# Re-ordering the drain of the attention rounds against the routing logits: projection waits, three logit banks, top-two in three parts, filler matmuls

A Trainium2 kernel in raw Bass, reviewed for correctness before it was run.

## The reference

~~~python
import numpy as np
import jax
import jax.numpy as jnp
def _softmax(x, axis=-1):
    return jax.nn.softmax(x, axis=axis)
def _gelu(x):
    return jax.nn.gelu(x, approximate=True)
def _silu(x):
    return jax.nn.silu(x)
def _sigmoid(x):
    return jax.nn.sigmoid(x)
def _layernorm(x, axis=-1, eps=1e-05):
    m = jnp.mean(x, axis=axis, keepdims=True)
    v = jnp.var(x, axis=axis, keepdims=True)
    return (x - m) / jnp.sqrt(v + eps)
def _scatter_add(tgt, idx, src, axis=0):
    return tgt.at[idx].add(src)
def _segment_sum(src, seg, n):
    return jax.ops.segment_sum(src, seg, n)
kernel_name = 'mk_perceiver_d1_seqx_r4_82156e'
def setup_inputs(seed: int=0):
    np.random.seed(seed)
    _w = jnp.asarray
    def _rec_inputs():
        import jax
        import jax.numpy as jnp
        _rk = jax.random.key(seed)
        x = 0.0002417 + 0.9998 * jax.random.normal(jax.random.fold_in(_rk, 1), (64, 32, 256), jnp.float32)
        _lenS = 32 - jax.random.randint(jax.random.fold_in(_rk, 7), (64,), 0, max(1, 32 // 4) + 1, jnp.int32)
        _lenS2 = 257 - jax.random.randint(jax.random.fold_in(_rk, 8), (64,), 0, max(1, 257 // 4) + 1, jnp.int32)
        _ctx_1024P = jax.random.normal(jax.random.fold_in(_rk, 11), (64, 16, 256), jnp.float32)
        _ctx_1024c = jax.random.dirichlet(jax.random.fold_in(_rk, 511), 0.3 * jnp.ones((16,), jnp.float32), (64, 257))
        _ctx_1024t = jnp.einsum('bsk,bkd->bsd', _ctx_1024c, _ctx_1024P)
        _ctx_1024t = _ctx_1024t * jax.lax.rsqrt(jnp.mean(jnp.square(_ctx_1024t)) + 1e-12) * 0.953939
        ctx_1024 = 7.22013e-05 + 1.00017 * (_ctx_1024t + 0.3 * jax.random.normal(jax.random.fold_in(_rk, 611), (64, 257, 256), jnp.float32))
        return (x, ctx_1024)
    x, ctx_1024 = _rec_inputs()
    def _L0_xattn_setup():
        import jax, jax.numpy as jnp
        import numpy as np
        D_MODEL = 256
        B, S = (4, 512)
        key = jax.random.key(seed)
        ks = jax.random.split(key, 10)
        s = 1.0 / np.sqrt(D_MODEL)
        return {'k': jax.random.normal(ks[0], (B, S, D_MODEL), jnp.float32), 'v': jax.random.normal(ks[1], (B, S, D_MODEL), jnp.float32), 'q': jax.random.normal(ks[2], (B, S, D_MODEL), jnp.float32), 'Wk': jax.random.normal(ks[3], (D_MODEL, D_MODEL), jnp.float32) * s, 'Wv': jax.random.normal(ks[4], (D_MODEL, D_MODEL), jnp.float32) * s, 'bv': jnp.zeros((D_MODEL,), jnp.float32), 'Wq': jax.random.normal(ks[5], (D_MODEL, D_MODEL), jnp.float32) * s, 'bq': jnp.zeros((D_MODEL,), jnp.float32), 'Wo': jax.random.normal(ks[6], (D_MODEL, D_MODEL), jnp.float32) * s, 'bo': jnp.zeros((D_MODEL,), jnp.float32)}
    _L0_xattn_all = _L0_xattn_setup()
    _L0_xattn_in = {k: v for k, v in _L0_xattn_all.items() if k in ('Wk', 'Wv', 'bv', 'Wq', 'bq', 'Wo', 'bo')}
    del _L0_xattn_all
    def _L0_attn_setup():
        import jax, jax.numpy as jnp
        import numpy as np
        B, T, DIM = (2, 256, 256)
        H, D = (16, 64)
        key = jax.random.key(seed)
        k1, k2, k3, k4 = jax.random.split(key, 4)
        s = DIM ** (-0.5)
        return {'x': jax.random.normal(k1, (B, T, DIM), jnp.float32), 'w_qkv': jax.random.normal(k2, (DIM, 3 * H * D), jnp.float32) * s, 'w_gate': jax.random.normal(k3, (DIM, H * D), jnp.float32) * s, 'w_out': jax.random.normal(k4, (H * D, DIM), jnp.float32) * s}
    _L0_attn_all = _L0_attn_setup()
    _L0_attn_in = {k: v for k, v in _L0_attn_all.items() if k in ('w_qkv', 'w_gate', 'w_out')}
    del _L0_attn_all
    def _L0_ffn_setup():
        import jax, jax.numpy as jnp
        import numpy as np
        NUM_EXPERTS = 8
        TOP_K = 2
        DIM = 256
        HIDDEN = 1024
        B, S = (2, 256)
        key = jax.random.key(seed)
        k_x, k_g, k_1, k_2, k_3 = jax.random.split(key, 5)
        s_d = 1.0 / np.sqrt(DIM)
        s_h = 1.0 / np.sqrt(HIDDEN)
        return {'x': jax.random.normal(k_x, (B, S, DIM), dtype=jnp.float32), 'gate_w': jax.random.normal(k_g, (NUM_EXPERTS, DIM), dtype=jnp.float32) * s_d, 'w1': jax.random.normal(k_1, (NUM_EXPERTS, HIDDEN, DIM), dtype=jnp.float32) * s_d, 'w2': jax.random.normal(k_2, (NUM_EXPERTS, DIM, HIDDEN), dtype=jnp.float32) * s_h, 'w3': jax.random.normal(k_3, (NUM_EXPERTS, HIDDEN, DIM), dtype=jnp.float32) * s_d}
    _L0_ffn_all = _L0_ffn_setup()
    _L0_ffn_in = {k: v for k, v in _L0_ffn_all.items() if k in ('gate_w', 'w1', 'w2', 'w3')}
    del _L0_ffn_all
    return {'x': x, 'ctx_1024': ctx_1024, 'L0_xattn_Wk': _L0_xattn_in['Wk'], 'L0_xattn_Wv': _L0_xattn_in['Wv'], 'L0_xattn_bv': _L0_xattn_in['bv'], 'L0_xattn_Wq': _L0_xattn_in['Wq'], 'L0_xattn_bq': _L0_xattn_in['bq'], 'L0_xattn_Wo': _L0_xattn_in['Wo'], 'L0_xattn_bo': _L0_xattn_in['bo'], 'L0_attn_w_qkv': _L0_attn_in['w_qkv'], 'L0_attn_w_gate': _L0_attn_in['w_gate'], 'L0_attn_w_out': _L0_attn_in['w_out'], 'L0_ffn_gate_w': _L0_ffn_in['gate_w'], 'L0_ffn_w1': _L0_ffn_in['w1'], 'L0_ffn_w2': _L0_ffn_in['w2'], 'L0_ffn_w3': _L0_ffn_in['w3']}
def reference(x, ctx_1024, L0_xattn_Wk, L0_xattn_Wv, L0_xattn_bv, L0_xattn_Wq, L0_xattn_bq, L0_xattn_Wo, L0_xattn_bo, L0_attn_w_qkv, L0_attn_w_gate, L0_attn_w_out, L0_ffn_gate_w, L0_ffn_w1, L0_ffn_w2, L0_ffn_w3):
    import jax
    import jax.numpy as jnp
    def _L0_xattn_ref(k, v, q, Wk, Wv, bv, Wq, bq, Wo, bo):
        import jax, jax.numpy as jnp
        import numpy as np
        D_MODEL = 256
        B, S = (4, 512)
        kp = jnp.einsum('bsd,ed->bse', k, Wk)
        vp = jnp.einsum('bsd,ed->bse', v, Wv) + bv
        qp = jnp.einsum('bsd,ed->bse', q, Wq) + bq
        scale = 1.0 / jnp.sqrt(jnp.float32(kp.shape[-1]))
        scores = jnp.einsum('bqd,bkd->bqk', qp, kp) * scale
        probs = jax.nn.softmax(scores, axis=-1)
        ctx = jnp.einsum('bqk,bkd->bqd', probs, vp)
        return jnp.einsum('bqd,ed->bqe', ctx, Wo) + bo
    def _L0_attn_ref(x, w_qkv, w_gate, w_out):
        import jax, jax.numpy as jnp
        import numpy as np
        B, T, DIM = (2, 256, 256)
        H, D = (16, 64)
        b, t, c = x.shape
        qkv = (x @ w_qkv).reshape(b, t, 3, H, D)
        q, k, v = (qkv[:, :, 0], qkv[:, :, 1], qkv[:, :, 2])
        gate = jax.nn.sigmoid((x @ w_gate).reshape(b, t, H, D))
        q = jax.nn.elu(q) + 1.0
        k = jax.nn.elu(k) + 1.0
        k_cum = jnp.cumsum(k, axis=1)
        kv = jnp.cumsum(k[..., None, :] * v[..., :, None], axis=1)
        numerator = jnp.einsum('bthj,bthij->bthi', q, kv)
        denominator = jnp.einsum('bthj,bthj->bth', q, k_cum)
        out = numerator / (denominator[..., None] + 1e-06)
        out = out * gate
        return out.reshape(b, t, H * D) @ w_out
    def _L0_ffn_ref(x, gate_w, w1, w2, w3):
        import jax, jax.numpy as jnp
        import numpy as np
        NUM_EXPERTS = 8
        TOP_K = 2
        DIM = 256
        HIDDEN = 1024
        B, S = (2, 256)
        orig_shape = x.shape
        xt = x.reshape(-1, orig_shape[-1])
        scores = xt @ gate_w.T
        top_vals, top_idx = jax.lax.top_k(scores, TOP_K)
        top_w = jax.nn.softmax(top_vals, axis=-1)
        combine = jnp.einsum('tke,tk->te', jax.nn.one_hot(top_idx, NUM_EXPERTS, dtype=xt.dtype), top_w)
        h = jax.nn.silu(jnp.einsum('td,ehd->eth', xt, w1)) * jnp.einsum('td,ehd->eth', xt, w3)
        ye = jnp.einsum('eth,edh->etd', h, w2)
        y = jnp.einsum('te,etd->td', combine, ye)
        return y.reshape(orig_shape)
    x = x + _L0_xattn_ref(ctx_1024, ctx_1024, _layernorm(x, axis=-1), L0_xattn_Wk, L0_xattn_Wv, L0_xattn_bv, L0_xattn_Wq, L0_xattn_bq, L0_xattn_Wo, L0_xattn_bo)
    x = x + _L0_attn_ref(_layernorm(x, axis=-1), L0_attn_w_qkv, L0_attn_w_gate, L0_attn_w_out)
    x = x + _L0_ffn_ref(_layernorm(x, axis=-1), L0_ffn_gate_w, L0_ffn_w1, L0_ffn_w2, L0_ffn_w3)
    return x
_drawn_inputs = setup_inputs
def setup_inputs(seed=0):
    import zlib
    import numpy as np
    out = dict(_drawn_inputs(seed))
    spreads = {'L0_xattn_bv': (0.0, 0.1), 'L0_xattn_bq': (0.0, 0.1), 'L0_xattn_bo': (0.0, 0.1)}
    factors = {}
    for name, (base, spread) in spreads.items():
        noise = np.random.default_rng([zlib.crc32(name.encode()), seed]).standard_normal(out[name].shape)
        drawn = base * np.exp(spread * noise) if base else spread * noise
        out[name] = jnp.asarray(drawn.astype(out[name].dtype))
    for name, factor in factors.items():
        out[name] = (out[name] * factor).astype(out[name].dtype)
    return out
~~~

## The kernel before

This version passed the check below.

Parts that the change does not touch are left out, as marked.

~~~python
from contextlib import ExitStack
import numpy as np
import concourse.bass as bass
from concourse import mybir
F32 = mybir.dt.float32
F32R = mybir.dt.float32r
I32 = mybir.dt.int32
U32 = mybir.dt.uint32
ALU = mybir.AluOpType
ACT = mybir.ActivationFunctionType
AX = mybir.AxisListType
P = 128
B, T, D = 64, 32, 256
S = 257
DC = D // P
BT = P // T
NT = B // BT
KC = S // P
H, HD = 16, 64
HF = H * HD
FC = HF // P
E, HID = 8, 1024
HC = HID // P
TOP = 2
SLOT_TILES = (TOP * NT * P + E * (P - 1)) // P
SLOTS = SLOT_TILES * P
TW = SLOT_TILES + SLOT_TILES % 2
MAXT = NT
LN_EPS = 1e-5
DEN_EPS = 1e-6
C_ID = 0
C_MASK = C_ID + P
C_TWOS = C_MASK + T
C_LOW = C_TWOS + P
C_ONES = C_LOW + P
C_BATCH = C_ONES + P
C_IOTA = C_BATCH + BT
C_STEP = C_IOTA + E
C_TILE = C_STEP + MAXT
# ... lines 40 to 44 left out
C_END = C_ID2 + TOP * NT
# ... lines 46 to 63 left out
def wait(eng, sem, value):
    if isinstance(value, int) and value <= 0:
        return
    eng.wait_ge(sem, value)
def skewed(eng, step, first, lo, hi, last):
    for t in range(first, lo):
        step(t, t % 2)
# ... lines 71 to 80 left out
def build(nc, ctx, a, out):
    BASE = 16512
    TOP_ADDR = 229344
    EXP_BYTES = 2 * DC * HID * 4
    W13_AT = TOP_ADDR - E * EXP_BYTES
    EARLY = 2
    LATE_AT = W13_AT + EARLY * EXP_BYTES
    slab = ctx.enter_context(nc.sbuf_tensor("slab", [P, (TOP_ADDR - BASE) // 4], F32))
# ... lines 89 to 109 left out
    W_OUT_AT = at["low"]
# ... lines 111 to 118 left out
    SW = 512
    NPIECE = DC * 4 * HF // SW
# ... lines 121 to 128 left out
    NBUF = 3
    def ctx_n(t):
        return ctx_n2[:, t % NBUF] if t % NBUF < 2 else ctx_n1
    ctx_t = place("ctx_t", [P, 2, BT, DC, S])
    ctx_l = place("ctx_l", [BT, NBUF, D])
# ... lines 134 to 154 left out
    zero = place("zero", [P, D])
    assert at["low"] <= W13_AT and at["late"] <= TOP_ADDR - 2 * DC * 4 * HF * 4, (at, W13_AT)
    at["low"], at["late"] = shared, LATE_AT
    neg = place("neg", [P, 2, 512], where="late")
    ex = place("ex", [P, 2, 512], where="late")
    att = place("att", [P, 2, FC, 2, T], where="late")
    den = place("den", [P, 2, FC * 2 * T], where="late")
    w_out_lo = place("w_out_lo", [P, FC, D], F32R, "late")
    goh = place("goh", [P, FC, 2 * P], F32R, "late")
    assert at["late"] <= TOP_ADDR - 2 * DC * 4 * HF * 4
    in_slot = nc.alloc_sbuf_tensor_at("in_slot", [P, NT * TOP, P], F32R, offset=at["low"])
    qT = place("qT", [P, FC, 2 * P])
    kT = place("kT", [P, FC, 2 * P])
    in_tile = nc.alloc_sbuf_tensor_at("in_tile", [P, NT * TOP, TW], F32, offset=at["low"])
    cmp2_at = at["low"] + 4 * NT * TOP * TW
    v_sb = place("v_sb", [P, 2, HF])
    what_id = nc.alloc_sbuf_tensor_at("what_id", [P, NT * TOP, TW], F32R, offset=at["low"])
    what_w = nc.alloc_sbuf_tensor_at("what_w", [P, NT * TOP, 2, TW], F32R, offset=at["low"] + 4 * NT * TOP * TW)
    gol_at = at["low"]
    gol = nc.alloc_sbuf_tensor_at("gol", [P, 2, FC, 2 * P], F32R, offset=at["low"])
    goT = place("goT", [P, 2, FC, 2 * P])
    xT3 = nc.alloc_sbuf_tensor_at("xT3", [P, 2, DC, 2 * P], F32, offset=at["low"])
    apart = nc.alloc_sbuf_tensor_at("apart", [P, 2, 4, P], F32, offset=at["low"])
    xT_hi = place("xT_hi", [P, DC, 2 * P], F32R)
    xT_lo = place("xT_lo", [P, DC, 2 * P], F32R)
    scan = [nc.alloc_sbuf_tensor_at(f"scan{i}", [P, NT + 8, E], F32, offset=at["low"] + i * 4 * (NT + 8) * E) for i in range(2)]
    xn2 = place("xn2", [P, 2, D])
    XN_T = NT - 2 * 2
    xn3_first = nc.alloc_sbuf_tensor_at("xn3_first", [P, XN_T, D], F32, offset=W13_AT)
    xn3_last = nc.alloc_sbuf_tensor_at("xn3_last", [P, NT - XN_T, D], F32, offset=gol_at)
    def xn3(t):
        return xn3_first[:, t, :] if t < XN_T else xn3_last[:, t - XN_T, :]
    def xn3_round(r):
        return xn3_first[:, 2 * r:2 * r + 2, :] if 2 * r < XN_T else xn3_last[:, 2 * r - XN_T:2 * r - XN_T + 2, :]
    PC = 1024
    LATE_T = NT - 4
    ACT_Q = 4
    mean3 = place("mean3", [P, 2])
    dif3 = place("dif3", [P, 2])
    sum3 = place("sum3", [P, 2])
    sq3 = place("sq3", [P, 2])
    rstd3 = place("rstd3", [P, 2])
    sc_at = at["low"]
    sc = place("sc", [P, NT, E])
    m8 = place("m8", [P, NT, 8])
    i8 = place("i8", [P, NT, 8], U32)
    pick_at = at["low"]
    pick = place("pick", [P, NT * TOP])
    chosen = place("chosen", [P, NT * TOP, E])
    both = place("both", [P, NT, E])
    tiles = [place(f"tiles{i}", [P, 4 + E]) for i in range(2)]
    rank = place("rank", [P, NT * TOP])
    lead = place("lead", [P, NT * TOP])
    inf = place("inf", [P, NT * TOP])
    tilef = place("tilef", [P, NT * TOP])
# ... lines 210 to 239 left out
    ps = ctx.enter_context(nc.psum_tensor("ps", [P, 8, 512], F32))
    xn_d = nc.dram_tensor("xn_d", ((NT + 1) * P, D), F32, kind="Internal").ap()
    def sem(name):
        return ctx.enter_context(nc.semaphore(name))
    l_con, l_wqk, l_wx, l_wo, l_z = (sem(n) for n in ("l_con", "l_wqk", "l_wx", "l_wo", "l_z"))
    XQ = 4
    FIRST_LN = (slice(0, NT // XQ), slice(NT // XQ, NT))
    LN2_T = NT // 2
    SECOND_LN = (slice(0, LN2_T), slice(LN2_T, NT))
# ... lines 249 to 255 left out
    (x_ln, x_tr, x_xnT, x_qk, x_qkT, x_sc, x_max, x_nmax, x_exp, x_plast, x_pt, x_pT, x_pv, x_norm, x_ct, x_cT,
     x_out, x_bias, x_x1, x_bn) = (sem("x_" + n) for n in (
         "ln", "tr", "xnT", "qk", "qkT", "sc", "max", "nmax", "exp", "plast", "pt", "pT", "pv", "norm", "ct", "cT",
         "out", "bias", "x1", "bn"))
    (a_ln, a_tr, a_hi, a_lo, a_qk, a_neg, a_e, a_qku, a_gt, a_gtu, a_v, a_vu, a_sc, a_att, a_den, a_de, a_rec, a_norm,
     a_num, a_o, a_y, a_x2, a_bn) = (sem("a_" + n) for n in (
         "ln", "tr", "hi", "lo", "qk", "neg", "e", "qk_used", "gate", "gate_used", "v", "v_used", "sc", "att", "den",
         "de", "rec", "norm", "num", "o", "y", "x2", "bn"))
# ... lines 264 to 277 left out
    def _(sp):
        def weight(buf, name, done):
            sp.dma_start(buf[:, :, :], a[name].rearrange("(c p) n -> p c n", p=P)).then_inc(done, 16)
        def load_x(q):
            ts = slice(q * NT // XQ, (q + 1) * NT // XQ)
            sp.dma_start(x_all[:, ts, :], a["x"][:, ts, :]).then_inc(l_x[q], 16)
        def load_ctxT(t, p):
            sp.dma_start(ctx_t[:, p, :, :, :].rearrange("p b c s -> p (b c s)"), a["ctxT"][t, :, :]).then_inc(l_ctxT[p], 16)
# ... lines 286 to 288 left out
        load_x(0)
        sp.dma_start(con[:, :], a["con"]).then_inc(l_con, 16)
        weight(wv, "Wv", l_wx)
        weight(wo, "WoT", l_wx)
# ... lines 293 to 341 left out
    def _(pool):
# ... lines 343 to 360 left out
        for r in range(NT // 2):
            rows = slice(2 * r * P, (2 * r + 2) * P)
            pool.wait_ge(a_x2, r + 1)
            pool.dma_start(out[rows, :].rearrange("(t p) d -> p t d", p=P), x_all[:, 2 * r:2 * r + 2, :]).then_inc(o_init, 16)
            pool.wait_ge(g_ln, 2 * r + 2)
# ... lines 366 to 390 left out
    def _(pe):
# ... lines 392 to 414 left out
        for ec in range(DC):
            pe.matmul(ps[:, 3, 0:D], bvb[:, ec, :], wo[:, ec, :], start=ec == 0, stop=False)
        pe.matmul(ps[:, 3, 0:D], ones[0:1, :], bor[0:1, :], start=False, stop=True).then_inc(s_mm, 1)
        pe.wait_ge(s_ev, 6)
        def tr(t, p):
# ... lines 420 to 447 left out
        def p_tr(t, p):
# ... lines 449 to 452 left out
            for kc in range(KC):
                pe.transpose(ps[:, 4, kc * P:(kc + 1) * P], prob[:, p, kc * P:(kc + 1) * P], ident)
            pe.transpose(ps[0:BT, 4, KC * P:(KC + 1) * P], p_last[:, p, :], ident).then_inc(x_pt, 1)
        def pv(t, p):
            if not valid(t, NT):
# ... lines 458 to 493 left out
        NR = NT // 2
        def a_trs(r):
            if not valid(r, NR):
                return
            wait(pe, a_ln, 2 * r + 2)
            wait(pe, a_o, 8 * r - 8)
            for dc in range(DC):
                for s in range(2):
                    m = pe.transpose(ps[:, 7 if r else 2, dc * 2 * P + s * P:dc * 2 * P + (s + 1) * P],
                                     xn2[:, s, dc * P:(dc + 1) * P], ident)
            m.then_inc(a_tr, 1)
        def across(bank, f):
            for half in range(2):
                cols = slice(f + half * P, f + (half + 1) * P)
                for dc in range(DC):
                    m = mm3(ps[:, bank, half * 2 * P:(half + 1) * 2 * P], wa_hi[:, dc, cols], wa_lo[:, dc, cols],
                            xT_hi[:, dc, :], xT_lo[:, dc, :], dc == 0, dc == DC - 1)
            return m
        def a_qks(r, ns):
            for n in ns:
                if n < 4:
                    wait(pe, a_vu, 4 * (r - 1) + n + 1)
                else:
                    wait(pe, a_qku, 8 * r + n - 3)
                across(n % 4, (n % 2) * HF + (n // 2) * 2 * P).then_inc(a_qk, 1)
        def a_gates(r, ns=range(4)):
            for n in ns:
                wait(pe, a_qku, 8 * r + n + 5)
                if r == NR - 1 and n == 3:
                    wait(pe, a_vu, 4 * r + 4)
                across(n, 3 * HF + n * 2 * P).then_inc(a_gt, 1)
        def a_values(r, s):
            for j in range(2):
                n = 2 * s + j
                wait(pe, a_qku if r == NR - 1 and n == 3 else a_gtu, 8 * r + 8 if r == NR - 1 and n == 3 else 4 * r + n + 1)
                f = 2 * HF + j * 512
                for dc in range(DC):
# ... lines 531 to 533 left out
        def a_scores(r, s):
            wait(pe, a_qku, 8 * r + 8)
            wait(pe, a_o, 8 * r)
            for c in range(FC):
                for b in range(BT):
                    tok = slice(s * P + b * T, s * P + (b + 1) * T)
                    for h in range(2):
                        rows = slice(h * HD, (h + 1) * HD)
                        m = pe.matmul(ps[b * T:(b + 1) * T, 4 + h, (s * FC + c) * T:(s * FC + c + 1) * T],
                                      kT[rows, c, tok], qT[rows, c, tok], start=True, stop=True,
                                      tile_position=(h * HD, b * T))
            if s == 1:
                m.then_inc(a_sc, 1)
        def a_dens(r):
            wait(pe, a_att, 2 * r + 2)
            for s in range(2):
                pe.matmul(ps[:, 4 + s, :], con[:, C_TWOS:C_TWOS + P], att[:, s, :, :, :].rearrange("p c h t -> p (c h t)"),
                          start=True, stop=True).then_inc(a_den, 1)
        def a_nums(r, s):
            wait(pe, a_norm, 2 * r + s + 1)
            wait(pe, a_x2, r)
            wait(pe, a_vu, 4 * r + 4)
            wait(pe, a_o, 8 * r + 4 * s)
            for c in range(FC):
                for h in range(2):
                    for b in range(BT):
                        rows = slice(b * T, (b + 1) * T)
                        m = pe.matmul(ps[h * HD:(h + 1) * HD, 4 + b, (s * FC + c) * T:(s * FC + c + 1) * T],
                                      v_sb[rows, s, (2 * c + h) * HD:(2 * c + h + 1) * HD], att[rows, s, c, h, :],
                                      start=True, stop=True, tile_position=(b * T, h * HD))
            m.then_inc(a_num, 1)
        def a_proj(r, u, s):
            wait(pe, a_o, 8 * r + 8)
            wait(pe, a_gl, 4 * r + 2 * s + 2)
            wait(pe, a_wr, 4)
            rows = slice(s * P, (s + 1) * P)
            for c in range(FC):
                m = mm3(ps[:, 6, s * D:(s + 1) * D], goh[:, c, rows], gol[:, u, c, rows], w_out_hi[:, c, :], w_out_lo[:, c, :],
                        c == 0, c == FC - 1)
            if s == 1:
                m.then_inc(a_y, 1)
        def astep(r, u):
            before = valid(r - 1, NR)
            if before:
                wait(pe, a_lo, r + 1)
                a_qks(r, range(0, 2))
                a_dens(r - 1)
            a_qks(r, range(2 if before else 6, 8))
            a_gates(r, range(4) if r < NR - 1 else range(3))
            for s in range(2):
                if before:
                    a_nums(r - 1, s)
                a_values(r, s)
            if r == NR - 1:
                a_scores(r, 0)
                a_gates(r, range(3, 4))
                a_scores(r, 1)
                return
            a_trs(r + 1)
            for s in range(2):
                if before:
                    a_proj(r - 1, 1 - u, s)
                a_scores(r, s)
        def g_trs(r):
            wait(pe, g_ln, 2 * r + 2)
            wait(pe, a_gtu, 2 * NT)
            wait(pe, g_xT, r - 1)
            for dc in range(DC):
                for s in range(2):
                    m = pe.transpose(ps[:, r % 2, dc * 2 * P + s * P:dc * 2 * P + (s + 1) * P],
                                     xn3(2 * r + s)[:, dc * P:(dc + 1) * P], ident)
            m.then_inc(g_tr, 1)
        def g_logits(r):
            wait(pe, g_xT, r + 1)
            bank = 2 if 2 * r < LATE_T else 3
            for s in range(2):
                t = 2 * r + s
                for dc in range(DC):
                    m = pe.matmul(ps[:, bank, t * E:(t + 1) * E], xT3[:, r % 2, dc, s * P:(s + 1) * P], gw[:, dc, :],
                                  start=dc == 0, stop=dc == DC - 1)
            m.then_inc(g_mm, 1)
        def ranks():
            pe.wait_ge(r_both, 1)
            pe.matmul(ps[:, 0, 0:NT * E], con[:, C_LOW:C_LOW + P], both[:, :, :].rearrange("p t e -> p (t e)"), start=True, stop=False)
            pe.matmul(ps[:, 0, 0:NT * E], ones, scan[0][:, 7:7 + NT, :].rearrange("p t e -> p (t e)"), start=False, stop=True)
            pe.matmul(ps[:, 1, 0:E], ones, scan[0][:, 7 + NT, :], start=True, stop=True).then_inc(r_rank, 1)
        def drain(r, u):
            a_proj(r - 1, 1 - u, 0)
            a_dens(r)
            a_proj(r - 1, 1 - u, 1)
            g_trs(0)
            g_trs(1)
            g_logits(0)
            a_nums(r, 0)
            g_trs(2)
            g_logits(1)
            g_trs(3)
            g_logits(2)
            a_nums(r, 1)
            g_trs(4)
            g_logits(3)
            g_trs(5)
            g_logits(4)
            a_proj(r, u, 0)
            g_logits(5)
            a_proj(r, u, 1)
            g_trs(6)
            g_logits(6)
            g_trs(7)
            g_logits(7)
            ranks()
        a_trs(0)
        xstep(NT - 1, 1)
        pe.wait_ge(s_split_lo, NPIECE)
        wait(pe, a_lo, 1)
        a_qks(0, range(0, 2))
        xstep(NT, 0)
        a_qks(0, range(2, 4))
        xstep(NT + 1, 1)
        a_qks(0, range(4, 6))
        for r in range(NR):
            astep(r, r % 2)
        drain(NR - 1, (NR - 1) % 2)
        for q in range(TOP * NT // 4):
            if q < TOP * NT // 4 - ACT_Q:
                pe.wait_ge(r_in, q + 1)
            else:
                pe.wait_ge(r_ain, q - (TOP * NT // 4 - ACT_Q) + 1)
            if q % 4 == 0:
                pe.wait_ge(r_id, q // 4 + 1)
            for n in range(4 * q, 4 * q + 4):
                m = pe.matmul(ps[:, 6, 0:TW], in_slot[:, n, :], what_id[:, n, :], start=n == 0, stop=n == TOP * NT - 1)
        m.then_inc(r_rows, 1)
        for q in range(TOP * NT // 4):
            if q % 4 == 0:
                pe.wait_ge(r_what, 2 * (q // 4 + 1))
            for n in range(4 * q, 4 * q + 4):
                m = pe.matmul(ps[:, 7, 0:2 * TW], in_slot[:, n, :], what_w[:, n, :, :].rearrange("p k t -> p (k t)"),
                              start=n == 0, stop=n == TOP * NT - 1)
        m.then_inc(r_tab, 1)
        def xtr(t):
            if not valid(t, SLOT_TILES):
                return
            wait(pe, f_xs, 16 * (t + 1))
            wait(pe, f_xl, t)
            for dc in range(DC):
                m = pe.transpose(ps[:, 6, dc * P:(dc + 1) * P], xs_sb[:, dc * P:(dc + 1) * P], ident)
            m.then_inc(f_xtr, 1)
        def up(t):
            if not valid(t, SLOT_TILES):
                return
            wait(pe, f_xl, t + 1)
            for c in range(4):
                wait(pe, f_silu if c % 2 == 0 else f_h, 2 * t - 1 + c // 2)
                wait(pe, f_ulo, 4 * t + c + 1)
                for dc in range(DC):
                    cols = slice(dc * 512, (dc + 1) * 512)
                    m = mm3(ps[:, c, :], xh[:, dc, :], xl[:, dc, :], w_hi[:, c, cols], w_lo[:, c, cols],
                            dc == 0, dc == DC - 1)
                m.then_inc(f_up, 1)
        def down(t):
# ... lines 695 to 698 left out
            for c in range(HC):
                half_ = c // (HC // 2)
                if c % (HC // 2) == 0:
                    wait(pe, f_dlo, 2 * t + half_ + 1)
                cols = slice(c % (HC // 2) * D, (c % (HC // 2) + 1) * D)
                m = mm3(ps[:, 7, 0:D], hh[:, c, :], hl[:, c, :], w_hi[:, 4 + half_, cols], w_lo[:, 4 + half_, cols],
                        c == 0, c == HC - 1)
                if c % (HC // 2) == HC // 2 - 1:
                    m.then_inc(f_dn, 1)
        def htr(t):
# ... lines 709 to 712 left out
            for c in range(HC):
                m = pe.transpose(ps[:, 4 + c // 4, (c % 4) * P:(c % 4 + 1) * P], h_sb[:, c * P:(c + 1) * P], ident)
            m.then_inc(f_t, 1)
        def fstep(t):
# ... lines 717 to 728 left out
    def _(act):
        def deviation(n, ts, k):
            act.wait_ge(s_var, k + 1)
            act.activation(rstd[n][:, ts], rstd[n][:, ts], ACT.Sqrt, bias=eps[:, 0:1]).then_inc(s_sqrt, 1)
        deviation(0, FIRST_LN[0], 0)
        act.wait_ge(s_mm, 1)
# ... lines 735 to 787 left out
        NR = NT // 2
        def a_hi_ev(r):
# ... lines 790 to 792 left out
            wait(act, a_v, 4 * r)
            act.activation(xT_hi[:, :, :], ps[:, 7 if r else 2, :].rearrange("p (c d) -> p c d", c=DC), ACT.Copy).then_inc(a_hi, 1)
        def elu_parts(r, ns):
            for n in ns:
# ... lines 797 to 804 left out
        def w_out_round():
# ... lines 806 to 808 left out
            for n in range(4):
                act.wait_ge(a_wl, n + 1)
                act.activation(pair(w_out_hi, n), pair(goh, n).bitcast(F32), ACT.Copy).then_inc(a_wr, 1)
        def gated_hi(r, u, s):
            wait(act, a_o, 8 * r + 4 * s + 4)
            wait(act, a_y, r)
            rows = slice(s * P, (s + 1) * P)
            for k in range(2):
                cs = slice(4 * k, 4 * k + 4)
                act.activation(goh[:, cs, rows], goT[:, u, cs, rows], ACT.Copy).then_inc(a_gh, 1)
        def den_ev(r):
            for s in range(2):
                wait(act, a_den, 2 * r + s + 1)
                act.activation(den[:, s, :], ps[:, 4 + s, :], ACT.Identity, bias=con[:, C_EPS2:C_EPS2 + 1]).then_inc(a_de, 1)
        def gates(r, u, ns=range(4)):
            for n in ns:
# ... lines 825 to 828 left out
        def values(r, s):
            for j in range(2):
                wait(act, a_v, 4 * r + 2 * s + j + 1)
                wait(act, a_num, 2 * (r - 1) + s + 1)
                act.activation(v_sb[:, s, j * 512:(j + 1) * 512], ps[:, 2 * s + j, :], ACT.Copy).then_inc(a_vu, 1)
        def g_sqrt(r):
            if not valid(r, NR):
                return
            wait(act, g_var, r + 1)
            act.activation(rstd3[:, :], rstd3[:, :], ACT.Sqrt, bias=eps[:, 0:1]).then_inc(g_sq, 1)
        def g_xT_ev(r):
            wait(act, g_tr, r + 1)
            wait(act, g_mm, r - 1)
            act.activation(xT3[:, r % 2, :, :], ps[:, r % 2, :].rearrange("p (c d) -> p c d", c=DC), ACT.Copy).then_inc(g_xT, 1)
        def astep(r, u):
            before = valid(r - 1, NR)
            if before:
                elu_parts(r, range(0, 2))
                den_ev(r - 1)
            elu_parts(r, range(2 if before else 6, 8))
            gates(r, u, range(4) if r < NR - 1 else range(3))
            for s in range(2):
                if before:
                    gated_hi(r - 1, 1 - u, s)
                values(r, s)
            if r == NR - 1:
                gates(r, u, range(3, 4))
            a_hi_ev(r + 1)
            if r == 0:
                deviation(1, SECOND_LN[1], len(FIRST_LN) + 1)
                w_out_round()
            g_sqrt(r - 2)
        def drain(r, u):
            den_ev(r)
            for k in range(4):
                g_xT_ev(k)
            gated_hi(r, u, 0)
            g_xT_ev(4)
            g_sqrt(r - 1)
            g_xT_ev(5)
            gated_hi(r, u, 1)
            g_xT_ev(6)
            g_sqrt(r)
            g_xT_ev(7)
        def in_slots(qs):
            for k, q in enumerate(qs):
                wait(act, r_ain, k - 1)
                for j in range(4):
                    m = act.activation(apart[:, k % 2, j, :], con[:, C_I128:C_I128 + P], ACT.Abs, scale=-1.0,
                                       bias=inf[:, 4 * q + j:4 * q + j + 1])
                m.then_inc(r_apart, 1)
                act.wait_ge(r_apart, k + 1)
                act.activation(in_slot[:, 4 * q:4 * q + 4, :].rearrange("p n s -> p (n s)"),
                               apart[:, k % 2, :, :].rearrange("p n s -> p (n s)"), ACT.Relu, scale=-1.0, bias=ones[:, 0:1]).then_inc(r_ain, 1)
        a_hi_ev(0)
        xstep(NT - 1, 1)
        elu_parts(0, range(0, 2))
        xstep(NT, 0)
        elu_parts(0, range(2, 6))
        for r in range(NR):
            astep(r, r % 2)
# ... lines 890 to 893 left out
        in_slots(range(TOP * NT // 4 - ACT_Q, TOP * NT // 4))
        def up_hi(t, cs, e):
            if not valid(t, SLOT_TILES):
                return
            for c in cs:
                wait(act, f_up, 4 * (t - 1) + c + 1)
                act.activation(w_hi[:, c, :].rearrange("p (c n) -> p c n", c=DC),
# ... lines 901 to 933 left out
        def expert(t):
            return act.value_load(tile_e[0:1, bass.ds(t, 1)], min_val=0, max_val=E - 1) if valid(t, SLOT_TILES) else None
        def fstep(t):
            e = expert(t + 1)
# ... lines 938 to 958 left out
    def _(dve):
# ... lines 960 to 963 left out
        groups = [0]
        def variance(n, ts, done):
            k = groups[0]
            groups[0] += 1
            even, odd = (lambda m: bn6[n][:, ts, m]), (lambda m: bn6[n][:, ts, 3 + m])
            mean_, rstd_, half_, sq_ = mean[n][:, ts], rstd[n][:, ts], half[:, ts], sq[:, ts]
            dve.wait_ge(done, ts.stop)
            dve.tensor_tensor(mean_, even(1), odd(1), ALU.add).then_inc(s_part, 1)
            dve.tensor_tensor(half_, even(1), odd(1), ALU.subtract).then_inc(s_part, 1)
# ... lines 973 to 980 left out
            dve.tensor_tensor(rstd_, rstd_, sq_, ALU.add).then_inc(s_var, 1)
        def inverse(n, ts, k):
            dve.wait_ge(s_sqrt, k + 1)
            dve.reciprocal(rstd[n][:, ts], rstd[n][:, ts]).then_inc(s_rstd, 1)
            dve.wait_ge(s_rstd, k + 1)
        def normed(dst, t, n, done):
# ... lines 987 to 1000 left out
        NR = NT // 2
# ... lines 1002 to 1092 left out
        def norm_att(r, s):
            wait(dve, a_rec, 4 * r + 2 * s + 2)
            a = att[:, s, :, :, :].rearrange("p c h t -> p (c h t)")
            dve.tensor_tensor(a, a, den[:, s, :], ALU.mult).then_inc(a_norm, 1)
        def gated(r, u, s):
            wait(dve, a_num, 2 * r + s + 1)
            for b in range(BT):
                g = goT[:, u, :, s * P + b * T:s * P + (b + 1) * T]
                num = ps[:, 4 + b, s * FC * T:(s + 1) * FC * T].rearrange("p (c t) -> p c t", t=T)
                dve.scalar_tensor_tensor(g, g, 1.0, num, ALU.add, ALU.mult).then_inc(a_o, 1)
        def pair(t, n):
            return t[:, 2 * n:2 * n + 2, :].rearrange("p c n -> p (c n)")
        def gated_lo(r, u, s):
            rows = slice(s * P, (s + 1) * P)
            for k in range(2):
# ... lines 1108 to 1116 left out
        def x2(r):
            rows = x_all[:, bass.ds(2 * r, 2), :].rearrange("p a d -> p (a d)")
            wait(dve, a_y, r + 1)
            dve.tensor_tensor(rows, ps[:, 6, :], rows, ALU.add).then_inc(a_x2, 1)
        def g_stats(r):
            if not valid(r, NR):
                return
            rows = bn6[2][:, 2 * r:2 * r + 2, :]
            wait(dve, a_x2, r + 1)
            for s in range(2):
                stats_of(2 * r + s, 2, a_bn)
# ... lines 1128 to 1147 left out
        def astep(r, u):
# ... lines 1149 to 1169 left out
            if before:
                for s in range(2):
                    gated(r - 1, 1 - u, s)
                    gated_lo(r - 1, 1 - u, s)
            a_lo_ev(r + 1)
            if r == 0:
                variance(1, SECOND_LN[1], x_bn)
                inverse(1, SECOND_LN[1], len(FIRST_LN) + 1)
                w_out_lows()
            g_stats(r - 2)
            if r == NR - 1:
                return
            g_lns(r - 2)
            if before:
                x2(r - 1)
        steps = [0]
        def link(m):
            steps[0] += 1
            m.then_inc(r_step, 1)
            dve.wait_ge(r_step, steps[0])
        def top_two(part):
            ts = slice(0, LATE_T) if part == 0 else slice(LATE_T, NT)
            n = ts.stop - ts.start
            ns = slice(ts.start * TOP, ts.stop * TOP)
            wait(dve, g_mm, ts.stop // 2)
            dve.tensor_copy(sc[:, ts, :].rearrange("p t e -> p (t e)"), ps[:, 2 + part, ts.start * E:ts.stop * E]).then_inc(g_sc, 1)
            wait(dve, g_sc, part + 1)
            for t in range(ts.start, ts.stop):
                dve.max(m8[:, t, :], sc[:, t, :]).then_inc(g_max, 1)
            wait(dve, g_max, ts.stop)
            for t in range(ts.start, ts.stop):
                dve.max_index(i8[:, t, :], m8[:, t, :], sc[:, t, :]).then_inc(g_idx, 1)
            wait(dve, g_idx, ts.stop)
            link(dve.tensor_copy(pick[:, ns].rearrange("p (t k) -> p t k", k=TOP), i8[:, ts, 0:TOP]))
            link(dve.tensor_tensor(chosen[:, ns, :], pick[:, ns].rearrange("p (n a) -> p n a", a=1).to_broadcast([P, n * TOP, E]),
                                   con[:, C_IOTA:C_IOTA + E].rearrange("p (a e) -> p a e", a=1).to_broadcast([P, n * TOP, E]),
                                   ALU.is_equal))
            by_k = chosen[:, ns, :].rearrange("p (t k) e -> p t k e", k=TOP)
            link(dve.tensor_tensor(both[:, ts, :], by_k[:, :, 0, :], by_k[:, :, 1, :], ALU.add))
        def places():
            dve.wait_ge(r_rank, 1)
            seen = ps[:, 0, 0:NT * E].rearrange("p (t e) -> p t e", e=E)
            by_k = lambda b: b[:, :, :].rearrange("p (t k) e -> p t k e", k=TOP)
            for k in range(TOP):
# ... lines 1214 to 1223 left out
        def in_slots(qs):
            for q in qs:
                dve.tensor_tensor(in_slot[:, 4 * q:4 * q + 4, :],
                                  con[:, C_I128:C_I128 + P].rearrange("p (a s) -> p a s", a=1).to_broadcast([P, 4, P]),
                                  inf[:, 4 * q:4 * q + 4].rearrange("p (n a) -> p n a", a=1).to_broadcast([P, 4, P]),
                                  ALU.is_equal).then_inc(r_in, 1)
        def counts():
            for b in scan:
                link(dve.memset(b[:, 0:8, :], 0.0))
            link(dve.tensor_copy(scan[0][:, 8:8 + LATE_T, :], both[:, 0:LATE_T, :]))
            cur = 0
            for d in (1, 2, 4, 8):
                link(dve.tensor_tensor(scan[1 - cur][:, 8:8 + LATE_T, :], scan[cur][:, 8:8 + LATE_T, :],
                                       scan[cur][:, 8 - d:8 - d + LATE_T, :], ALU.add))
                cur = 1 - cur
            assert cur == 0
            for b in tiles:
                link(dve.memset(b[:, 0:4], 0.0))
        def drain(r, u):
            masks(r)
            g_lns(r - 2)
            recip(r, 0)
            recip(r, 1)
            x2(r - 1)
            norm_att(r, 0)
            recip(r, 2)
            recip(r, 3)
            norm_att(r, 1)
            gated(r, u, 0)
            g_stats(r - 1)
            gated(r, u, 1)
            gated_lo(r, u, 0)
            gated_lo(r, u, 1)
            g_lns(r - 1)
            top_two(0)
            x2(r)
            g_stats(r)
            g_lns(r)
            counts()
        a_lo_ev(0)
        xstep(NT - 1, 1)
        elu(0, 0)
        elu(0, 1)
        xstep(NT, 0)
        elu(0, 2)
        elu(0, 3)
        xstep(NT + 1, 1)
        elu(0, 4)
        elu(0, 5)
        dve.wait_ge(s_split_lo, NPIECE)
        for r in range(NR):
            astep(r, r % 2)
        drain(NR - 1, (NR - 1) % 2)
        def up_lo(t, cs, e):
            if not valid(t, SLOT_TILES):
                return
            for c in cs:
                wait(dve, f_uhi, 4 * t + c + 1)
                dve.tensor_tensor(w_lo[:, c, :].rearrange("p (c n) -> p c n", c=DC),
                                  w13[:, bass.ds(e, 1), c % 2, :, c // 2 * 512:(c // 2 + 1) * 512].rearrange("p a c n -> p (a c) n"),
                                  w_hi[:, c, :].bitcast(F32).rearrange("p (c n) -> p c n", c=DC), ALU.subtract).then_inc(f_ulo, 1)
        def expert(t):
            return dve.value_load(tile_e[0:1, bass.ds(t, 1)], min_val=0, max_val=E - 1) if valid(t, SLOT_TILES) else None
        top_two(1)
        for t in range(LATE_T, NT - 1):
            link(dve.tensor_tensor(scan[0][:, 8 + t, :], scan[0][:, 7 + t, :], both[:, t, :], ALU.add))
        dve.tensor_tensor(scan[0][:, 7 + NT, :], scan[0][:, 6 + NT, :], both[:, NT - 1, :], ALU.add).then_inc(r_both, 1)
        dve.tensor_tensor(dv[:, :], m8[:, :, 1], m8[:, :, 0], ALU.subtract).then_inc(r_d, 1)
        dve.wait_ge(r_e1, 1)
        link(dve.tensor_scalar(e1p[:, :], e1[:, :], 1.0, None, ALU.add))
        link(dve.reciprocal(top_w[:, :, 0], e1p[:, :]))
        link(dve.tensor_tensor(top_w[:, :, 1], e1[:, :], top_w[:, :, 0], ALU.mult))
        flat = top_w[:, :, :].rearrange("p t k -> p (t k)")
        link(dve.tensor_copy(w_h[:, :], flat))
        link(dve.tensor_tensor(w_l[:, :], flat, w_h[:, :].bitcast(F32), ALU.subtract))
        places()
        in_slots(range(TOP * NT // 4 - ACT_Q))
        link(dve.tensor_tensor(cmp[:, :, :], ps[:, 1, 0:E].rearrange("p (e a) -> p e a", a=1).to_broadcast([P, E, MAXT]),
                               con[:, C_STEP:C_STEP + MAXT].rearrange("p (a m) -> p a m", a=1).to_broadcast([P, E, MAXT]),
                               ALU.is_gt))
        link(dve.reduce_sum(tiles[0][:, 4:], cmp[:, :, :], AX.X))
        cur = 0
# ... lines 1306 to 1316 left out
        for h in range(2):
            n = TOP * NT // 2
            ns = slice(h * n, (h + 1) * n)
            link(dve.tensor_tensor(in_tile[:, ns, :], con[:, C_TILE:C_TILE + TW].rearrange("p (a t) -> p a t", a=1).to_broadcast([P, n, TW]),
                                   over_tiles(tilef[:, ns], n), ALU.is_equal))
            dve.tensor_tensor(what_id[:, ns, :], in_tile[:, ns, :], over_tiles(con[:, C_ID2 + h * n:C_ID2 + (h + 1) * n], n), ALU.mult).then_inc(r_id, 1)
        link(dve.tensor_tensor(cmp2[:, :, :], con[:, C_TILE:C_TILE + SLOT_TILES].rearrange("p (t a) -> p t a", a=1).to_broadcast([P, SLOT_TILES, E]),
                               end[:, 4:].rearrange("p (a e) -> p a e", a=1).to_broadcast([P, SLOT_TILES, E]), ALU.is_ge))
        link(dve.reduce_sum(tef[:, :], cmp2[:, :, :], AX.X))
        dve.tensor_scalar(tile_e[:, :], tef[:, :], float(E - 1), None, ALU.min).then_inc(r_map, 1)
        def weight_rows(h):
            n = TOP * NT // 2
            ns = slice(h * n, (h + 1) * n)
            dve.tensor_tensor(what_w[:, ns, 0, :], in_tile[:, ns, :], over_tiles(w_h[:, ns].bitcast(F32), n), ALU.mult).then_inc(r_what, 1)
            dve.tensor_tensor(what_w[:, ns, 1, :], in_tile[:, ns, :], over_tiles(w_l[:, ns].bitcast(F32), n), ALU.mult).then_inc(r_what, 1)
        weight_rows(0)
        dve.wait_ge(r_rows, 1)
        link(dve.tensor_scalar(spare[:, :], ps[:, 6, 0:SLOT_TILES], 0.0, con[:, C_SPARE1:C_SPARE1 + 1], ALU.is_equal, ALU.mult))
        dve.scalar_tensor_tensor(slot_row[:, :], ps[:, 6, 0:SLOT_TILES], -1.0, spare[:, :], ALU.add, ALU.add).then_inc(r_done, 1)
        weight_rows(1)
# ... lines 1337 to 1349 left out
        def times(t, j):
# ... lines 1351 to 1353 left out
            wait(dve, f_silu, 2 * t + j + 1)
            cols = slice(j * 512, (j + 1) * 512)
            dve.tensor_tensor(h_sb[:, cols], h_sb[:, cols], ps[:, 2 * j + 1, :], ALU.mult).then_inc(f_h, 1)
        def x_lo(t):
# ... lines 1358 to 1386 left out
def kernel(x, ctx_1024, L0_xattn_Wk, L0_xattn_Wv, L0_xattn_bv, L0_xattn_Wq, L0_xattn_bq, L0_xattn_Wo, L0_xattn_bo,
# ... lines 1388 to 1411 left out
    for name, value in arrays.items():
        value = np.ascontiguousarray(value)
        ins[f"in_{name}"] = value
        args[name] = nc.dram_tensor(f"in_{name}", value.shape, F32, kind="ExternalInput").ap()
    out = nc.dram_tensor("out_x", ((NT + 1) * P, D), F32, kind="ExternalOutput").ap()
# ... lines 1417 to 1420 left out
~~~

## The change

The change shortens the tail where the last attention round, the third layer norm and the routing logits meet. The logits and the top-two selection are cut into three parts, each in its own PSUM bank, so that VectorE can rank the first twelve tiles while TensorE still works on later ones. The last round's output projection moves ahead of the later logit rounds, and each half of a projection starts as soon as its own half of the gated output is ready. Short runs of unread matmuls in bank 5 keep the PE clock warm around the routing steps.

~~~diff
--- before.py
+++ after.py
@@ -186,9 +186,13 @@
         return xn3_first[:, t, :] if t < XN_T else xn3_last[:, t - XN_T, :]
     def xn3_round(r):
         return xn3_first[:, 2 * r:2 * r + 2, :] if 2 * r < XN_T else xn3_last[:, 2 * r - XN_T:2 * r - XN_T + 2, :]
     PC = 1024
+    PARTS = ((0, 6), (6, NT - 4), (NT - 4, NT))
+    LOGIT_BANK = (2, 3, 4)
     LATE_T = NT - 4
+    def part_of(t):
+        return sum(t >= hi for lo, hi in PARTS)
     ACT_Q = 4
     mean3 = place("mean3", [P, 2])
     dif3 = place("dif3", [P, 2])
     sum3 = place("sum3", [P, 2])
@@ -561,17 +565,18 @@
                         m = pe.matmul(ps[h * HD:(h + 1) * HD, 4 + b, (s * FC + c) * T:(s * FC + c + 1) * T],
                                       v_sb[rows, s, (2 * c + h) * HD:(2 * c + h + 1) * HD], att[rows, s, c, h, :],
                                       start=True, stop=True, tile_position=(b * T, h * HD))
             m.then_inc(a_num, 1)
-        def a_proj(r, u, s):
-            wait(pe, a_o, 8 * r + 8)
+        def a_proj(r, u, s, cs=range(FC)):
+            wait(pe, a_o, 8 * r + 4 * s + 4)
             wait(pe, a_gl, 4 * r + 2 * s + 2)
+            wait(pe, a_x2, r)
             wait(pe, a_wr, 4)
             rows = slice(s * P, (s + 1) * P)
-            for c in range(FC):
+            for c in cs:
                 m = mm3(ps[:, 6, s * D:(s + 1) * D], goh[:, c, rows], gol[:, u, c, rows], w_out_hi[:, c, :], w_out_lo[:, c, :],
                         c == 0, c == FC - 1)
-            if s == 1:
+            if s == 1 and c == FC - 1:
                 m.then_inc(a_y, 1)
         def astep(r, u):
             before = valid(r - 1, NR)
             if before:
@@ -604,45 +609,51 @@
                                      xn3(2 * r + s)[:, dc * P:(dc + 1) * P], ident)
             m.then_inc(g_tr, 1)
         def g_logits(r):
             wait(pe, g_xT, r + 1)
-            bank = 2 if 2 * r < LATE_T else 3
+            bank = LOGIT_BANK[part_of(2 * r)]
             for s in range(2):
                 t = 2 * r + s
                 for dc in range(DC):
                     m = pe.matmul(ps[:, bank, t * E:(t + 1) * E], xT3[:, r % 2, dc, s * P:(s + 1) * P], gw[:, dc, :],
                                   start=dc == 0, stop=dc == DC - 1)
             m.then_inc(g_mm, 1)
+        def warm(n):
+            for _ in range(n):
+                pe.matmul(ps[:, 5, 0:256], ident, con[:, 0:256], start=True, stop=True)
         def ranks():
             pe.wait_ge(r_both, 1)
             pe.matmul(ps[:, 0, 0:NT * E], con[:, C_LOW:C_LOW + P], both[:, :, :].rearrange("p t e -> p (t e)"), start=True, stop=False)
             pe.matmul(ps[:, 0, 0:NT * E], ones, scan[0][:, 7:7 + NT, :].rearrange("p t e -> p (t e)"), start=False, stop=True)
             pe.matmul(ps[:, 1, 0:E], ones, scan[0][:, 7 + NT, :], start=True, stop=True).then_inc(r_rank, 1)
         def drain(r, u):
-            a_proj(r - 1, 1 - u, 0)
+            a_proj(r - 1, 1 - u, 0, range(0, FC // 2))
             a_dens(r)
+            a_proj(r - 1, 1 - u, 0, range(FC // 2, FC))
             a_proj(r - 1, 1 - u, 1)
             g_trs(0)
             g_trs(1)
             g_logits(0)
             a_nums(r, 0)
             g_trs(2)
             g_logits(1)
+            a_nums(r, 1)
             g_trs(3)
             g_logits(2)
-            a_nums(r, 1)
+            a_proj(r, u, 0)
+            a_proj(r, u, 1)
+            g_logits(3)
             g_trs(4)
-            g_logits(3)
             g_trs(5)
             g_logits(4)
-            a_proj(r, u, 0)
+            g_trs(6)
             g_logits(5)
-            a_proj(r, u, 1)
-            g_trs(6)
             g_logits(6)
             g_trs(7)
             g_logits(7)
+            warm(6)
             ranks()
+            warm(20)
         a_trs(0)
         xstep(NT - 1, 1)
         pe.wait_ge(s_split_lo, NPIECE)
         wait(pe, a_lo, 1)
@@ -670,8 +681,9 @@
             for n in range(4 * q, 4 * q + 4):
                 m = pe.matmul(ps[:, 7, 0:2 * TW], in_slot[:, n, :], what_w[:, n, :, :].rearrange("p k t -> p (k t)"),
                               start=n == 0, stop=n == TOP * NT - 1)
         m.then_inc(r_tab, 1)
+        warm(4)
         def xtr(t):
             if not valid(t, SLOT_TILES):
                 return
             wait(pe, f_xs, 16 * (t + 1))
@@ -859,17 +871,18 @@
                 w_out_round()
             g_sqrt(r - 2)
         def drain(r, u):
             den_ev(r)
-            for k in range(4):
+            for k in range(3):
                 g_xT_ev(k)
             gated_hi(r, u, 0)
+            gated_hi(r, u, 1)
+            g_xT_ev(3)
+            g_sqrt(r - 1)
             g_xT_ev(4)
-            g_sqrt(r - 1)
             g_xT_ev(5)
-            gated_hi(r, u, 1)
+            g_sqrt(r)
             g_xT_ev(6)
-            g_sqrt(r)
             g_xT_ev(7)
         def in_slots(qs):
             for k, q in enumerate(qs):
                 wait(act, r_ain, k - 1)
@@ -1187,13 +1200,13 @@
             steps[0] += 1
             m.then_inc(r_step, 1)
             dve.wait_ge(r_step, steps[0])
         def top_two(part):
-            ts = slice(0, LATE_T) if part == 0 else slice(LATE_T, NT)
+            ts = slice(*PARTS[part])
             n = ts.stop - ts.start
             ns = slice(ts.start * TOP, ts.stop * TOP)
             wait(dve, g_mm, ts.stop // 2)
-            dve.tensor_copy(sc[:, ts, :].rearrange("p t e -> p (t e)"), ps[:, 2 + part, ts.start * E:ts.stop * E]).then_inc(g_sc, 1)
+            dve.tensor_copy(sc[:, ts, :].rearrange("p t e -> p (t e)"), ps[:, LOGIT_BANK[part], ts.start * E:ts.stop * E]).then_inc(g_sc, 1)
             wait(dve, g_sc, part + 1)
             for t in range(ts.start, ts.stop):
                 dve.max(m8[:, t, :], sc[:, t, :]).then_inc(g_max, 1)
             wait(dve, g_max, ts.stop)
@@ -1249,17 +1262,18 @@
             recip(r, 2)
             recip(r, 3)
             norm_att(r, 1)
             gated(r, u, 0)
+            gated_lo(r, u, 0)
+            gated(r, u, 1)
+            gated_lo(r, u, 1)
             g_stats(r - 1)
-            gated(r, u, 1)
-            gated_lo(r, u, 0)
-            gated_lo(r, u, 1)
+            top_two(0)
             g_lns(r - 1)
-            top_two(0)
             x2(r)
             g_stats(r)
             g_lns(r)
+            top_two(1)
             counts()
         a_lo_ev(0)
         xstep(NT - 1, 1)
         elu(0, 0)
@@ -1283,9 +1297,9 @@
                                   w13[:, bass.ds(e, 1), c % 2, :, c // 2 * 512:(c // 2 + 1) * 512].rearrange("p a c n -> p (a c) n"),
                                   w_hi[:, c, :].bitcast(F32).rearrange("p (c n) -> p c n", c=DC), ALU.subtract).then_inc(f_ulo, 1)
         def expert(t):
             return dve.value_load(tile_e[0:1, bass.ds(t, 1)], min_val=0, max_val=E - 1) if valid(t, SLOT_TILES) else None
-        top_two(1)
+        top_two(2)
         for t in range(LATE_T, NT - 1):
             link(dve.tensor_tensor(scan[0][:, 8 + t, :], scan[0][:, 7 + t, :], both[:, t, :], ALU.add))
         dve.tensor_tensor(scan[0][:, 7 + NT, :], scan[0][:, 6 + NT, :], both[:, NT - 1, :], ALU.add).then_inc(r_both, 1)
         dve.tensor_tensor(dv[:, :], m8[:, :, 1], m8[:, :, 0], ALU.subtract).then_inc(r_d, 1)
~~~

## The check

The check is the build for the chip, then a run in the instruction-level simulator with its race detector on. The run must end, and the outputs must be finite and agree with the reference within bounds. The ways it can end:

A. it passes
B. a data race: two accesses to the same memory (SBUF, PSUM or DRAM) that nothing orders, a PSUM bank conflict among them
C. a semaphore race: a wait that different increments can meet, or an increment or clear that is not ordered with a wait and can change what the wait sees
D. deadlock or hang: instructions wait on each other for ever, whether the build finds the cycle, the simulator stops, or the run times out
E. NaN or inf turns up in an output or on the way
F. wrong values: finite, but they differ from the reference by more than the check allows
G. a read of memory that was never written or still holds another tile's data, or an access out of bounds
H. the build refuses the kernel: no space, an operand or instruction that the hardware rules do not allow, or a check of the builder such as low-precision accumulation
I. the chip stops the program with an error

## The review, before the run

Constants: NT = 16, NR = 8, FC = 8, BT = 4. The drain runs with r = 7, u = 1.

**Progress of the drain.**
- ACT's `g_xT_ev(0..2)` need only `g_trs(0..2)` and `g_mm` >= 1. PE issues all of these before it needs `gated_hi(7)`.
- `gated(7,1,0)` raises `a_o` to 60, which releases `gated_hi(7,1,0)` and `a_nums(7,1)`. `gated_lo(7,1,0)` then has its high parts, and `a_num` = 16 releases `gated(7,1,1)`.
- `top_two(0)` waits for `g_mm` >= 3. `g_logits(2)` comes before `a_proj(7)` on PE, so this is met.
- `g_trs(6)` needs `g_lns(6)`, which needs `g_sqrt(6)`. ACT reaches that after `g_xT_ev(3)`.
- `x2(7)` needs `a_y` = 8, which PE raises before `g_logits(3)`. `g_xT_ev(7)` needs `g_mm` >= 6, met by `g_logits(5)`.
- No cycle found.

**Counts.** `top_two` waits for `g_mm` 3, 6, 8; `g_sc` 1, 2, 3; `g_max` and `g_idx` 6, 12, 16. All match the increments. `a_y` still rises once per round through `s == 1 and c == FC - 1`. `counts()` reads `both[:, 0:12]` after parts 0 and 1.

**Logit banks.** Part 0 is in bank 2, part 1 in bank 3, part 2 in bank 4. VectorE reads a part only after PE has left its bank. Bank 4 is free by then, because `a_proj(7,1,1)` waits for `a_o` 64. Safe.

**`warm`.** It writes bank 5, whose last reader is `gated(7,1,1)` with b = 1. The `a_o` 64 wait precedes it on PE. Its operands are loaded constants. Safe.

**Split projection of round 6.** `a_dens(7)` uses banks 4 and 5, so the open group in bank 6 keeps its written-bits. Safe.

**SBUF reuse.** `xn3_last` overlays `gol[:, 0]`. `x2(6)` waits for the end of `a_proj(6)` before `g_lns(6)` writes there. `xT3` and banks 0 and 1 keep their two-deep waits. `goh` and `gol` halves are disjoint. The expert-weight loads on SP are not shown. If one relied on `a_y` to imply `g_trs(5)`, that order is now reversed.

**Bank 6 in `a_proj`: the place of least trust.** The wait went from `a_o` >= 8r + 8 to `wait(pe, a_o, 8 * r + 4 * s + 4)`. `a_nums` puts batch b = 2 in bank 6, with s = 0 in columns 0–255 and s = 1 in columns 256–511. `a_proj(..., 0)` writes columns 0–255 of that same bank on all partitions.

In the steady rounds another wait covers the gap. `a_trs(r + 1)` waits for `a_o` >= 8r before `a_proj(r - 1)`, so all eight reads of that round are done. For round 6, `a_scores(7, 0)` waits for `a_o` >= 56.

For round 7 nothing covers it. PE runs `a_nums(7,1)` (`a_o` >= 60), `g_trs(3)`, `g_logits(2)`, then `a_proj(7,1,0)` with `a_o` >= 60, `a_gl` >= 30 and `a_x2` >= 7. VectorE meets all of these before it starts `gated(7,1,1)`, whose third instruction reads `ps[:, 6, 256:512]`.

So a PE write and a VectorE read of bank 6, on the same quadrants, have no order. The columns are disjoint, so the values should survive in a plain model. The Trainium skill's PSUM page says such a pair collides whatever the columns, and must be guarded by bank and quadrant.

The old code respected that rule: `a_nums` waits `8 * r + 4 * s` although its columns never overlap the ones being read. The new `wait(pe, a_x2, r)` orders only the previous round's `x2`. Only `a_proj(7,1,1)` waits for 64, after the first half has already been written.

**Numerics.** The arithmetic and accumulation order are unchanged.

Chances: A 0.22, B 0.67, C 0.02, D 0.03, E 0.01, F 0.02, G 0.01, H 0.01, I 0.01.

Forecast: B

## The result

The version failed with a data race.

~~~text
PsumBankConflict: PSUM bank conflict (core 0): PE WRITE(ps) and the earlier DVE READ(ps) both use PSUM bank 6, partitions 0-31, and nothing orders them: the earlier instruction is DVE instruction #505 and engine PE is only synchronized with DVE instructions through #502. Two engines may not access one 2048-byte PSUM bank within the same 32-partition quadrant at the same time, reads included and whether or not their bytes overlap (here partitions 0-127 on DVE and 0-127 on PE): the bank is one single-ported RAM per partition and the hardware does not arbitrate. On trn2 the NEFF runs to completion and NRT reports TRAINIUM_NC_ERROR_TYPE_PSUM_COLLISION (NRT_EXEC_COMPLETED_WITH_ERR, code 1004), a colliding read can return corrupted data and a colliding Activation or DVE write is mostly dropped; measured for every pairing of a PE write, an Activation read or write and a DVE read or write in one block, clean across quadrants and across banks. Order the two with a semaphore wait, or put them on different banks. (neuron-cc's scheduler fences such pairs, in a pass concourse does not run; Tile serializes the accesses to each PSUM bank.)
Prior Instruction I-8543 : DVE TensorScalarPtr out=[dt.float32@goT_117_set+2240:[[4096, 128], [256, 8], [1, 32]]] in=[dt.float32@goT_117_set+2240:[[4096, 128], [256, 8], [1, 32]], 1, dt.float32@ps_set+3328:[[4096, 128], [1, 256]]] op0=AluOpType.add reverse0=False op1=AluOpType.mult reverse1=False apply_transpose=False is_tensor_scalar_addr=False is_scalar_tensor_tensor=True is_tensor_tensor_scan=False negate_second_output=False  update:S[a_o]++1
Current Instruction I-5692 :  PE Matmult wait:S[a_w_out_round]>=4 out=[dt.float32@ps_set+3072:[[4096, 128], [1, 256]]] in=[dt.float32r@w_out_hi_67_set:[[2048, 128], [1, 256]], dt.float32r@goh_108_set:[[2048, 128], [1, 128]]] start_tensor_calc=True stop_tensor_calc=False tile_size=(128, 128) tile_position=(0, 0) 
~~~

## The repair

A later version passed the same check. Against the failing version:

~~~diff
--- before.py
+++ after.py
@@ -561,21 +561,20 @@
             for c in range(FC):
                 for h in range(2):
                     for b in range(BT):
                         rows = slice(b * T, (b + 1) * T)
                         m = pe.matmul(ps[h * HD:(h + 1) * HD, 4 + b, (s * FC + c) * T:(s * FC + c + 1) * T],
                                       v_sb[rows, s, (2 * c + h) * HD:(2 * c + h + 1) * HD], att[rows, s, c, h, :],
                                       start=True, stop=True, tile_position=(b * T, h * HD))
             m.then_inc(a_num, 1)
         def a_proj(r, u, s, cs=range(FC)):
-            wait(pe, a_o, 8 * r + 4 * s + 4)
+            wait(pe, a_o, 8 * r + 8)
             wait(pe, a_gl, 4 * r + 2 * s + 2)
-            wait(pe, a_x2, r)
             wait(pe, a_wr, 4)
             rows = slice(s * P, (s + 1) * P)
             for c in cs:
                 m = mm3(ps[:, 6, s * D:(s + 1) * D], goh[:, c, rows], gol[:, u, c, rows], w_out_hi[:, c, :], w_out_lo[:, c, :],
                         c == 0, c == FC - 1)
             if s == 1 and c == FC - 1:
                 m.then_inc(a_y, 1)
         def astep(r, u):
             before = valid(r - 1, NR)
~~~

## Why

**The fault.** The change rewrote the first wait of `a_proj` as `wait(pe, a_o, 8 * r + 4 * s + 4)`. That lets half `s` of the projection start once its own half of `gated` is done. The condition suits the data in `goh` and `gol`, but not PSUM bank 6.

Two users of bank 6 matter here. `a_proj` writes `ps[:, 6, s * D:(s + 1) * D]`. `gated` reads `ps[:, 4 + b, s * FC * T:(s + 1) * FC * T]`, which is bank 6 at b = 2. So half 0 of the projection (columns 0–255) shares the bank with the half-1 read (columns 256–511).

**Decoding the message.**
- The read is at `ps_set+3328`, which is 6 × 512 + 256: bank 6, s = 1, b = 2.
- Its output is at `goT_117_set+2240`. Since 2240 = 2048 + 128 + 64, this is u = 1, s = 1, b = 2.
- The write is at `ps_set+3072` over 256 columns: `a_proj` with s = 0.

So the round is odd. Rounds 1, 3 and 5 are covered, because in `astep` the call `a_trs(r + 1)` waits for `a_o` >= 8r before `a_proj(r - 1, ...)`. That leaves round 7, in `drain`.

**Order of events.** On PE, `a_nums(r, 1)`, `g_trs(3)` and `g_logits(2)` come before `a_proj(r, u, 0)`. The call then waits for `a_o` >= 60, `a_gl` >= 30 and `a_x2` >= 7. On VectorE, `gated(r, u, 0)` and `gated_lo(r, u, 0)` meet the first two, and `x2(r - 1)` has met the third earlier. Then `gated(r, u, 1)` issues four reads, the third from bank 6.

The message agrees: PE is synchronized through #502 and the read is #505, the third instruction after it. #502 then fits the last instruction of `gated_lo(r, u, 0)`, if nothing uncounted lies between.

At least two edits were needed to open the hole. The old VectorE order ran `gated(r,u,1)` before `gated_lo(r,u,0)`, so `a_gl` >= 30 would also have implied the bank 6 read. The change swapped them and weakened the wait. The weakened wait was not run alone.

**The repair.** `wait(pe, a_o, 8 * r + 8)` makes both halves wait for `a_o` = 64, that is, for all eight `gated` instructions of the round. The b = 2, s = 1 read is the seventh, so the write now follows it. This is a true ordering, not a silencing of the check. It gives up the early start of half 0 in the last round. A wait for 8r + 7 should also cover the read (not run).

Removing `wait(pe, a_x2, r)` has nothing to do with the fault. `a_nums(r, s)` already makes PE wait for `a_x2` >= r before `a_proj(r, ...)`. On VectorE, `x2(r - 1)` also precedes `gated(r, ...)`.

The repair touches only these two lines, and the result passes. So the three logit banks, the split projection, the new VectorE order and `warm` all stand as changed.

**Not settled.** No run shows whether the two accesses really overlap in time.

## On a chip

It can do harm on a chip. The Trainium skill's PSUM page says a TensorE write and a VectorE read of one bank and 32-partition quadrant at the same time raise `PSUM_COLLISION` (status 1004) and mostly give the reader wrong data, even at disjoint columns. Whether the two overlap in a given run depends on timing, which nothing shown settles.

## The review in hindsight

The forecast and the named place were both right. The deciding step was to compare the banks instead of the columns: `a_nums` puts b = 2 in bank 6, `a_proj` writes bank 6, and "VectorE meets all of these before it starts `gated(7,1,1)`, whose third instruction reads `ps[:, 6, 256:512]`". The message names that read, three instructions past the last one PE is synchronized with. The review also explained why the steady rounds and round 6 are covered, which leaves round 7.

One sentence is too broad: "`a_nums` waits `8 * r + 4 * s` although its columns never overlap the ones being read." The wait also covers the previous round's reads at the same `s`, which are the same columns. Only the surplus, such as the four reads of half 0 before `a_nums(r, 1)`, guards disjoint columns.

The review also left out the second edit. With `gated(r, u, 1)` still ahead of `gated_lo(r, u, 0)` on VectorE, the `a_gl` wait would have supplied the order.

## What to carry to other kernels

When a wait is loosened so that half of a job can start early, list every access, read or write, that another engine makes to the PSUM banks it touches, not only the producers of its operands. Disjoint columns do not separate two engines: the guard goes by bank and 32-partition quadrant. Check the first and last trips by themselves, since a steady loop may be covered by a neighbouring wait that the drain lacks. When the order on one engine is changed, ask again what each later increment there used to imply.
